# Layer-normed cross-attention with residual, followed by a token-shift gated feed-forward block

A Trainium2 kernel in raw Bass, and a series of changes to it. Each change is traced through the code, then its result is given.

Part1 projects the context to keys and values, splits them into high and low parts and stores them to DRAM scratch. Part2 handles 32 tiles of 256 tokens: it normalises x, projects queries, takes a softmax over 128 keys for eight head pairs, applies the output projection, and adds x and the bias in xr before storing to x1. Part3 normalises x1 in tiles of 512 tokens, mixes neighbouring tokens, and forms a squared-ReLU feed-forward gated by a sigmoid. The Tensor engine multiplies into PSUM banks, the Scalar engine makes the high parts, the Vector and GpSimd engines make the low parts, and the sync engine issues most of the DMAs. Semaphores with running counts, some given a head start by `sem_inc`, order the hand-overs between engines.

## The inputs

The reference program's inputs, by name, type and shape:

~~~text
x: float32 [4, 2048, 512]
ctx_1024: float32 [4, 128, 512]
mask_BxS2_bf1: bool [4, 128]
L0_xattn_Wq: float32 [512, 1024]
L0_xattn_bq: float32 [1024]
L0_xattn_Wk: float32 [512, 1024]
L0_xattn_bk: float32 [1024]
L0_xattn_Wv: float32 [512, 1024]
L0_xattn_bv: float32 [1024]
L0_xattn_Wo: float32 [1024, 512]
L0_xattn_bo: float32 [512]
L0_ffn_W_r: float32 [512, 512]
L0_ffn_W_k: float32 [512, 512]
L0_ffn_W_v: float32 [512, 512]
L0_ffn_mu_r: float32 [512]
L0_ffn_mu_k: float32 [512]
~~~

## The kernel

This version passes the check below. Parts that the changes do not touch are left out, as marked.

~~~python
import numpy as np
import concourse.bass as bass
from concourse import mybir
from contextlib import ExitStack
F32, F32R, U8 = mybir.dt.float32, mybir.dt.float32r, mybir.dt.uint8
ALU, ACT, AX = mybir.AluOpType, mybir.ActivationFunctionType, mybir.AxisListType
P = 128
B, S, D = 4, 2048, 512
KEYS, HEADS, DH = 128, 16, 64
HD = HEADS * DH
DC = D // P
PAIRS = HEADS // 2
TOK = 256
TT = TOK // P
TPB = S // TOK
TILES = B * TPB
N3 = 512
T3 = N3 // P
TPB3 = S // N3
SCALE = float(DH) ** -0.5
EPS = 1e-5
BIG = 3e38
ONE = 1
# ... lines 24 to 35 left out
    def statistics(dve, n):
        dve.wait_ge(xa_in, 16 * n + 16)
        for j in range(TT):
            nc.vector.bn_stats(st[:, j, :], xa[:, j, :]).then_inc(stats, 1)
        dve.drain()
        for j in range(TT):
            nc.vector.bn_aggr(mv[:, j, :], st[:, j, :]).then_inc(stats, 1)
        dve.wait_ge(stats, 2 * TT * n + 2 * TT)
        nc.vector.tensor_scalar(ve, mv[:, :, 1], EPS, None, ALU.add).then_inc(var_ready, 1)
# ... lines 45 to 49 left out
    def rstd_newton(dve, n):
        dve.wait_ge(ln_y0, 2 * n + 2)
        dve.wait_ge(xn_ready, TT * n)
        nc.vector.tensor_tensor(ya, y0, y0, ALU.mult).then_inc(newton, 1)
        dve.wait_ge(newton, 3 * n + 1)
        nc.vector.tensor_tensor(ya, ya, ve, ALU.mult).then_inc(newton, 1)
        dve.wait_ge(newton, 3 * n + 2)
        nc.vector.tensor_scalar(ya, ya, -0.5, 1.5, ALU.mult, ALU.add).then_inc(newton, 1)
        dve.wait_ge(newton, 3 * n + 3)
        nc.vector.tensor_tensor(rstd, ya, y0, ALU.mult).then_inc(rstd_step, 1)
        dve.wait_ge(rstd_step, n + 1)
        nc.vector.scalar_tensor_tensor(nmr, mv[:, :, 0], -1.0, rstd, ALU.mult, ALU.mult).then_inc(rstd_ready, 1)
    def normalise(act, n, j):
        if j == 0:
            act.wait_ge(rstd_ready, n + 1)
            act.wait_ge(xt_done, 2 * n)
        nc.scalar.activation(xn[:, j, :], xa[:, j, :], ACT.Identity, bias=nmr[:, j:j + 1],
                             scale=rstd[:, j:j + 1]).then_inc(xn_ready, 1)
    return statistics, rsqrt_seed, rstd_newton, normalise
def part1(nc, t, d):
    with ExitStack() as ctx:
        def sb(name, shape, dt=F32):
            return ctx.enter_context(nc.sbuf_tensor(name, shape, dt))
        def sem(name):
            return ctx.enter_context(nc.semaphore(name))
# ... lines 75 to 91 left out
        ps = [ctx.enter_context(nc.psum_tensor(f"p1_{i}", [P, 512], F32)) for i in range(8)]
# ... lines 93 to 113 left out
        with nc.Block() as block:
            @block.sync
            def _(sp):
# ... lines 117 to 125 left out
                for i, (src, _, _) in enumerate(jobs):
# ... lines 127 to 130 left out
                    if i == 1:
                        sp.dma_start(bk_col[:, :], d["bk"].rearrange("(c p) -> p c", p=P), allow_slow_non_contiguous=True).then_inc(small_in, 16)
                        sp.dma_start(t["bq_col"][:, :], d["bq"].rearrange("(c p) -> p c", p=P), allow_slow_non_contiguous=True).then_inc(small_in, 16)
                        sp.dma_start(t["bo_row"][:, :], d["bo"].partition_broadcast(P)).then_inc(small_in, 16)
                    if i == 4:
# ... lines 136 to 142 left out
            @block.scalar
            def _(act):
                nc.scalar.preload_act_table_set("natural_log_exp_and_others")
                def weight_hi(i):
                    raw_ready(act, i)
                    nc.scalar.activation(jobs[i][1], raw[i % 3], ACT.Identity).then_inc(w_hi, 1)
                def store(to_h, to_l, i, hi, lo):
                    act.wait_ge(lo, i + 1)
                    act.wait_ge(hi, i + 1)
                    act.dma_start(to_h, kout_h[:, i % 4, :].bitcast(F32)).then_inc(kv_out[i % 4], 16)
                    act.dma_start(to_l, kout_l[:, i % 4, :].bitcast(F32)).then_inc(kv_out[i % 4], 16)
                def store_keys(c):
                    store(d["k_h"][:, c, :], d["k_l"][:, c, :], c, k_hi, k_lo)
                def store_values(i):
                    b, n = i % B, slice(i // B * 512, i // B * 512 + 512)
                    store(d["v_h"][:, b, n], d["v_l"][:, b, n], i, v_hi, v_lo)
                weight_hi(0)
                for c in range(DC):
                    act.wait_ge(ctx_t, c + 1)
                    nc.scalar.activation(c_h[:, c, :], ps[4 + c][:, :], ACT.Identity).then_inc(c_hi, 1)
                weight_hi(1)
                rsqrt_seed(act, 0)
# ... lines 165 to 169 left out
                for c in range(PAIRS):
                    act.wait_ge(k_mm, c + 1)
                    if c >= 4:
                        act.wait_ge(kv_out[c % 4], 32)
                    nc.scalar.activation(kout_h[:, c % 4, :], ps[c % 4][:, :], ACT.Identity,
                                         bias=bk_col[:, c:c + 1]).then_inc(k_hi, 1)
                    if c:
                        store_keys(c - 1)
# ... lines 178 to 180 left out
                for i in range(2 * B):
                    act.wait_ge(v_f, i + 1)
                    act.wait_ge(kv_out[i % 4], 32 * (PAIRS // 4 + i // 4))
                    nc.scalar.activation(kout_h[:, i % 4, :], v32[:, i % 2, :], ACT.Identity).then_inc(v_hi, 1)
                    if i:
                        store_values(i - 1)
# ... lines 187 to 189 left out
                for i in range(4):
                    act.wait_ge(kv_out[i], 32 * (PAIRS + 2 * B) // 4)
            @block.gpsimd
            def _(pool):
                nc.gpsimd.memset(kout_h[:, 0:2, :].bitcast(F32), 0.0).then_inc(filled, 1)
                nc.gpsimd.memset(kout_l[:, 0:2, :].bitcast(F32), 1.0).then_inc(filled, 1)
                for i, (_, th, tl) in enumerate(jobs):
                    pool.wait_ge(w_hi, i + 1)
                    nc.gpsimd.tensor_tensor(tl[:, 0:2, :], raw[i % 3][:, 0:2, :], th[:, 0:2, :], ALU.subtract).then_inc(wlo_pool, 1)
# ... lines 199 to 218 left out
                def weight_lo(i):
                    dve.wait_ge(w_hi, i + 1)
                    nc.vector.tensor_tensor(jobs[i][2][:, 2:4, :], raw[i % 3][:, 2:4, :], jobs[i][1][:, 2:4, :],
                                            ALU.subtract).then_inc(wlo_dve, 1)
# ... lines 223 to 291 left out
def part2(nc, t, d):
    with ExitStack() as ctx:
        def sb(name, shape, dt=F32):
            return ctx.enter_context(nc.sbuf_tensor(name, shape, dt))
        def sem(name):
            return ctx.enter_context(nc.semaphore(name))
        def bank(name):
            return ctx.enter_context(nc.psum_tensor(name, [P, 512], F32))
# ... lines 300 to 334 left out
        AHEAD = 2
        x_t = d["x"].rearrange("(n j p) d -> n p j d", p=P, j=TT)
        x1_t = d["x1"].rearrange("(n j p) d -> n p j d", p=P, j=TT)
        def steps(eng, step):
            step(0, 0, 0, first=True, opens=True)
            with eng.Fori(0, B - 1) as b:
                with eng.Fori(0, (TPB - 2) // 2) as i:
                    step(b * TPB + i * 2 + 1, b, 1)
                    step(b * TPB + i * 2 + 2, b, 0)
                step(b * TPB + (TPB - 1), b, 1, switch=True)
                step(b * TPB + TPB, b + 1, 0, opens=True)
            with eng.Fori(0, (TPB - 4) // 2) as i:
                step(i * 2 + (B - 1) * TPB + 1, B - 1, 1)
                step(i * 2 + (B - 1) * TPB + 2, B - 1, 0)
            step(TILES - 3, B - 1, 1, third_next=False)
            step(TILES - 2, B - 1, 0, third_next=False, after_next=False)
            step(TILES - 1, B - 1, 1, third_next=False, after_next=False, next_tile=False)
# ... lines 352 to 355 left out
        KG, KK, VV = 2, 6, 4
        HALF = [slice(0, PAIRS // 2), slice(PAIRS // 2, PAIRS)]
        with nc.Block() as block:
            @block.sync
            def _(sp):
# ... lines 361 to 378 left out
                def load_x(n, to, s):
                    sp.dma_start(to[:, :, :], x_t[n]).then_inc(s, 16)
# ... lines 381 to 401 left out
                def store(R):
                    sp.wait_ge(x1_done, TT * R + TT + ONE)
                    sp.dma_start(x1_t[R], xr[:, :, :]).then_inc(x1_out, 16)
                def step(T, b, odd, switch=False, opens=False, third_next=True, after_next=True, next_tile=True, first=False):
                    if opens:
                        sp.wait_ge(exp_done, PAIRS * T + AHEAD)
# ... lines 408 to 411 left out
                    if not first:
                        sp.wait_ge(x1_out, T * 16)
                        load_x(T - 1, xr, xr_in)
                    max_row(T, 1)
# ... lines 416 to 421 left out
                    if not next_tile:
                        sp.wait_ge(g_mm, PAIRS * TILES)
                        sp.wait_ge(q_mm, PAIRS * TILES)
                        sp.wait_ge(xt_done, 2 * TILES)
                        x1_first = d["x1"].rearrange("(n j p) d -> n p j d", p=P, j=T3)[0]
                        sp.dma_start(t["rows"][:, :, :], x1_first).then_inc(next_in, 16)
# ... lines 428 to 443 left out
                    if switch:
                        sp.wait_ge(pv_mm, PAIRS * T + PAIRS + AHEAD)
                        load_v(b + 1, 1)
                steps(sp, step)
                sp.wait_ge(x1_out, TILES * 16)
                load_x(TILES - 1, xr, xr_in)
                for j in range(TT):
                    sp.wait_ge(x1_done, TT * (TILES - 1) + j + 1 + ONE)
                    sp.dma_start(x1_t[TILES - 1][:, j, :], xr[:, j, :]).then_inc(x1_out, 16)
                sp.wait_ge(x1_out, TILES * 16 + 32)
                sp.wait_ge(next_in, 64)
            @block.tensor
            def _(pe):
                def transposes(n, k, bank=pg):
                    if k == 0:
                        pe.wait_ge(xn_ready, TT * n + TT)
# ... lines 460 to 464 left out
                def query(n, p, odd):
# ... lines 466 to 473 left out
                    last.then_inc(q_mm, 1)
                def guard(n, p, batches=None):
                    if batches is not None and p % (PAIRS // 2) == 0:
                        pe.wait_ge(kg_in[p // (PAIRS // 2)], 16 * KG * batches)
# ... lines 478 to 482 left out
                    last.then_inc(g_mm, 1)
                def max_transpose(n, half, bank=pg):
                    for j in range(TT):
                        last = nc.tensor.transpose(bank[0:PAIRS, j * P:(j + 1) * P],
# ... lines 487 to 551 left out
                pe.wait_ge(v_set, 2)
                def step(T, b, odd, switch=False, opens=False, third_next=True, after_next=True, next_tile=True, first=False):
                    for p in range(PAIRS):
                        scores(T, p, b)
                        if p == PAIRS - 1 and not first:
                            output(T - 1, p)
                        between_maxima(T, p, after_next, next_tile)
                        if next_tile:
                            query(T + 1, p, 1 - odd)
                        if 0 < p < PAIRS - 1 and not first:
                            output(T - 1, p)
                        bank_pg_read(T, p, after_next, next_tile)
                        if p:
                            if next_tile:
                                guard(T + 1, p - 1, b + 2 if switch else None)
                            values(T, p - 1, b)
                        else:
                            guard(T, PAIRS - 1)
                            if not first:
                                values(T - 1, PAIRS - 1, None)
                                output(T - 1, 0)
# ... lines 573 to 577 left out
            def _(act):
                nc.scalar.preload_act_table_set("natural_log_exp_and_others")
                act.sem_inc(exp_done, AHEAD)
                act.sem_inc(inv0_done, ONE)
                def x_hi(n, k, odd, bank=pg):
                    if not (type(n) is int and n < 3):
                        act.wait_ge(x1_done, TT * (n - 3) + ONE)
                    if not (type(n) is int and n == 0):
                        act.wait_ge(xl_done, 2 * n + k - 1)
                    act.wait_ge(xt_done, 2 * n + k + 1)
                    nc.scalar.activation(x_h[:, odd, 2 * k:2 * k + 2, :].rearrange("p c n -> p (c n)"), bank[:, :], ACT.Identity)
                    nc.scalar.activation(stage[:, k, :], bank[:, :], ACT.Identity).then_inc(xh_done, 1)
                def q_hi(n, p):
                    act.wait_ge(q_mm, PAIRS * n + p + 1)
                    nc.scalar.activation(q_h[:, p, :], pq[p % 2][:, 0:TOK], ACT.Identity,
                                         bias=t["bq_col"][:, p:p + 1]).then_inc(qh_done, 1)
                def max_hi(n, half, bank=pg):
                    act.wait_ge(maxt_mm, 2 * n + half + 1)
                    nc.scalar.activation(nmax_t[:, half, :], bank[0:PAIRS, 0:TOK], ACT.Identity).then_inc(maxt_done, 1)
                def exponentials(T, p, b, col):
                    if p == 0:
                        act.wait_ge(mb_in[col], 16 * b + 16)
                    act.wait_ge(s_mm, PAIRS * T + p + 1)
                    act.wait_ge(pv_mm, PAIRS * T + p - 2 + 1 + AHEAD)
                    nc.scalar.activation(e32[:, p % 2, :], psc[:, :], ACT.Exp, bias=mb[:, col:col + 1], scale=SCALE)
                    nc.scalar.activation(e_h[:, p % 2, :], psc[:, :], ACT.Exp, bias=mb[:, col:col + 1],
                                         scale=SCALE).then_inc(exp_done, 1)
                def sum_inverse_seed(T, p):
                    act.wait_ge(inv0_done, PAIRS * T + p + ONE)
                    act.wait_ge(pv_mm, PAIRS * T + p + 1 + AHEAD)
                    nc.scalar.activation(lnz[DH:P, :], px[p % 2][DH:P, 0:TOK], ACT.Ln)
                    nc.scalar.activation(lnz[0:DH, :], px[p % 2][0:DH, TOK:2 * TOK], ACT.Ln).then_inc(lnz_done, 1)
                    act.wait_ge(lnz_done, PAIRS * T + p + 1)
                    act.wait_ge(o_done, PAIRS * T + p - 2 + 1 + AHEAD)
                    nc.scalar.activation(inv0[:, p % 2, :], lnz[:, :], ACT.Exp, scale=-1.0).then_inc(inv0_done, 1)
                def o_hi(T, p):
                    act.wait_ge(o_done, PAIRS * T + p + 1 + AHEAD)
                    nc.scalar.activation(o_h[:, p, :], o32[:, p % 2, :], ACT.Identity).then_inc(oh_done, 1)
                def y_copy(R, last=False):
                    act.wait_ge(x1_done, TT * R + ONE)
                    act.wait_ge(xl_done, 2 * TILES if last else 2 * R + 8)
                    for j in range(TT):
                        act.wait_ge(y_mm, TT * R + j + 1)
                        nc.scalar.activation(stage[:, j, :], py[j][:, :], ACT.Identity).then_inc(y_read, 1)
                for k in range(2):
                    x_hi(0, k, 0, py[k])
                for p in range(PAIRS):
                    q_hi(0, p)
                    if p == 0:
                        rsqrt_seed(act, 1)
                    if p == 1:
                        normalise(act, 1, 0)
                        normalise(act, 1, 1)
                    if p in (4, 5):
                        x_hi(1, p - 4, 1, px[p - 4])
                max_hi(0, 0, psc)
                rsqrt_seed(act, 2)
                def step(T, b, odd, switch=False, opens=False, third_next=True, after_next=True, next_tile=True, first=False):
                    for p in range(PAIRS):
                        for at in behind(T, p, 2, first):
                            sum_inverse_seed(*at)
                        exponentials(T, p, b, 0 if opens else 1)
                        if p == 1:
                            max_hi(T, 1)
                        if p == 5 and next_tile:
                            max_hi(T + 1, 0)
                        if after_next and p in (4, 6):
                            x_hi(T + 2, p // 2 - 2, odd)
                        if p == PAIRS - 1 and not first:
                            y_copy(T - 1, not after_next)
                        if third_next and p == PAIRS - 1:
                            rsqrt_seed(act, T + 3)
                        if next_tile:
                            q_hi(T + 1, p)
                        for at in behind(T, p, 3, first):
                            o_hi(*at)
                        if after_next and p in (1, 2):
                            normalise(act, T + 2, p - 1)
                steps(act, step)
                for p in (PAIRS - 2, PAIRS - 1):
                    sum_inverse_seed(TILES - 1, p)
                    o_hi(TILES - 1, p - 1)
                o_hi(TILES - 1, PAIRS - 1)
            @block.gpsimd
            def _(pool):
                pool.sem_inc(ol_done, AHEAD)
                def e_lo(T, p):
                    pool.wait_ge(exp_done, PAIRS * T + p + 1 + AHEAD)
                    nc.gpsimd.tensor_tensor(e_l[:, p % 2, :], e32[:, p % 2, :], e_h[:, p % 2, :], ALU.subtract).then_inc(el_done, 1)
                def o_lo(T, p):
                    pool.wait_ge(oh_done, PAIRS * T + p + 1)
                    nc.gpsimd.tensor_tensor(o_l[:, p, :], o32[:, p % 2, :], o_h[:, p, :], ALU.subtract).then_inc(ol_done, 1)
                def x_lo(n, k, odd):
                    pool.wait_ge(xh_done, 2 * n + k + 1)
                    nc.gpsimd.tensor_tensor(x_l[:, odd, 2 * k:2 * k + 2, :].rearrange("p c n -> p (c n)"), stage[:, k, :],
                                            x_h[:, odd, 2 * k:2 * k + 2, :].rearrange("p c n -> p (c n)"), ALU.subtract).then_inc(xl_done, 1)
                def residual(R):
                    pool.wait_ge(xb_done, R + 1)
                    for j in range(TT):
                        pool.wait_ge(y_read, TT * R + j + 1 + ONE)
                        nc.gpsimd.tensor_tensor(xr[:, j, :], stage[:, j, :], xr[:, j, :], ALU.add).then_inc(x1_done, 1)
                def add_bo(R):
                    pool.wait_ge(xr_in, 16 * R + 16)
                    nc.gpsimd.tensor_tensor(xr[:, :, :], xr[:, :, :], t["bo_row"][:, :].unsqueeze(1).broadcast_to([P, TT, D]),
                                            ALU.add).then_inc(xb_done, 1)
                x_lo(0, 0, 0)
                x_lo(0, 1, 0)
# ... lines 685 to 688 left out
                x_lo(1, 1, 1)
                def step(T, b, odd, switch=False, opens=False, third_next=True, after_next=True, next_tile=True, first=False):
                    for p in range(PAIRS):
                        e_lo(T, p)
                        for at in behind(T, p, 3, first):
                            o_lo(*at)
                        if after_next and p in (4, 6):
                            x_lo(T + 2, (p - 4) // 2, odd)
                        if p == 3 and not first:
                            add_bo(T - 1)
                        if p == PAIRS - 1 and not first:
                            residual(T - 1)
                steps(pool, step)
                for p in range(PAIRS - 3, PAIRS):
                    o_lo(TILES - 1, p)
                add_bo(TILES - 1)
            @block.vector
            def _(dve):
                nc.vector.memset(kg[0:DH, :, 1, :].bitcast(F32), 0.0)
                nc.vector.memset(kg[DH:P, :, 0, :].bitcast(F32), 0.0).then_inc(kg_set, 1)
                dve.sem_inc(pv_mm, AHEAD)
                dve.sem_inc(o_done, AHEAD)
                dve.sem_inc(x1_done, ONE)
# ... lines 712 to 720 left out
                def maxima(n, p):
                    dve.wait_ge(g_mm, PAIRS * n + p + 1)
                    nc.vector.tensor_reduce(nmax[:, :, 2 * p:2 * p + 2],
                                            pg[:, :].rearrange("p (j h k) -> p j h k", j=TT, h=2),
                                            axis=AX.X, op=ALU.max, negate=True).then_inc(max_done, 1)
                def divide(T, p):
                    g = PAIRS * T + p
                    dve.wait_ge(inv0_done, g + 1 + ONE)
                    dve.wait_ge(ol_done, g - 2 + 1 + AHEAD)
                    nc.vector.tensor_tensor(res0[DH:P, :], px[p % 2][DH:P, 0:TOK], inv0[DH:P, p % 2, :], ALU.mult)
                    nc.vector.tensor_tensor(res0[0:DH, :], px[p % 2][0:DH, TOK:2 * TOK], inv0[0:DH, p % 2, :], ALU.mult).then_inc(norm_step, 1)
                    dve.wait_ge(norm_step, 2 * g + 1)
                    nc.vector.scalar_tensor_tensor(ninv[:, :], res0[:, :], 2.0, inv0[:, p % 2, :],
                                                   ALU.subtract, ALU.mult).then_inc(norm_step, 1)
                    dve.wait_ge(norm_step, 2 * g + 2)
                    nc.vector.scalar_tensor_tensor(o32[0:DH, p % 2, :], px[p % 2][0:DH, 0:TOK], -1.0, ninv[DH:P, :],
                                                   ALU.mult, ALU.mult)
                    nc.vector.scalar_tensor_tensor(o32[DH:P, p % 2, :], px[p % 2][DH:P, TOK:2 * TOK], -1.0, ninv[0:DH, :],
                                                   ALU.mult, ALU.mult).then_inc(o_done, 1)
# ... lines 740 to 746 left out
                statistics(dve, 2)
                def step(T, b, odd, switch=False, opens=False, third_next=True, after_next=True, next_tile=True, first=False):
                    for p in range(PAIRS):
                        if p == 0:
                            maxima(T, PAIRS - 1)
                        for at in behind(T, p, 2, first):
                            divide(*at)
                        if next_tile:
                            q_lo(T + 1, p)
                        if p and next_tile:
                            maxima(T + 1, p - 1)
                        if third_next and p == 6:
                            statistics(dve, T + 3)
                        if after_next and p == 0:
                            rstd_newton(dve, T + 2)
                steps(dve, step)
                divide(TILES - 1, PAIRS - 2)
                divide(TILES - 1, PAIRS - 1)
                dve.wait_ge(xb_done, TILES)
                for j in range(TT):
                    dve.wait_ge(y_mm, TT * (TILES - 1) + j + 1)
                    nc.vector.tensor_tensor(xr[:, j, :], py[j][:, :], xr[:, j, :], ALU.add).then_inc(x1_done, 1)
def part3(nc, t, d):
    with ExitStack() as ctx:
        def sb(name, shape, dt=F32):
            return ctx.enter_context(nc.sbuf_tensor(name, shape, dt))
        def sem(name):
            return ctx.enter_context(nc.semaphore(name))
        def bank(name):
            return ctx.enter_context(nc.psum_tensor(name, [P, 512], F32))
        W = ("W_k", "W_r", "W_v")
# ... lines 778 to 790 left out
        m_l = {"r": sb("mr_l", [P, DC, N3], F32R), "k": sb("mk_l", [P, DC, N3], F32R)}
        rl, a32 = sb("rl", [P, 2, N3]), sb("a32", [P, 2, N3])
        a_h, a_l = sb("a_h", [P, DC, N3], F32R), sb("a_l", [P, DC, N3], F32R)
        gate = sb("gate", [P, T3, D])
        res = sb("res", [P, T3, D])
        pt, pk, pr = [bank("pt0"), bank("pt1")], [bank("pk0"), bank("pk1")], [bank(f"pr{i}") for i in range(4)]
        wbanks = pk + pr + pr + pt
        mu_in = sem("mu_in")
        wt_mm, wh_done, wl_done = sem("wt_mm"), sem("wh_done"), sem("wl_done")
        stats, var_ready, y0_done, newton, rstd_done, power_set = (sem(n) for n in (
            "stats3", "var3_ready", "y03_done", "newton3", "rstd3_done", "power_set"))
        x1_in = [sem(f"x1_in{i}") for i in range(TPB3)]
        xn_done, xt_mm, xt_cp, carry, dx_done = sem("xn3_done"), sem("xt_mm"), sem("xt_cp"), sem("carry"), sem("dx_done")
# ... lines 804 to 808 left out
        LAST = B * TPB3 - 1
        def steps(eng, step):
            with eng.Fori(0, B - 1) as b:
                for i in range(TPB3):
                    step(b * TPB3 + i, i)
            for i in range(TPB3):
                step((B - 1) * TPB3 + i, i)
        with nc.Block() as block:
            @block.sync
            def _(sp):
                sp.dma_start(mu["r"][:, :], d["mu_r"].rearrange("(c p) -> p c", p=P), allow_slow_non_contiguous=True).then_inc(mu_in, 16)
                sp.dma_start(mu["k"][:, :], d["mu_k"].rearrange("(c p) -> p c", p=P), allow_slow_non_contiguous=True).then_inc(mu_in, 16)
                for i in (1, 2):
                    sp.dma_start(x1[i][:, :, :], x1_t[i]).then_inc(x1_in[i], 16)
                def step(n, i):
                    if not (type(n) is int and n + 3 > LAST):
                        sp.wait_ge(res_done, n * T3 + ONE)
                        sp.dma_start(x1[(i + 3) % TPB3][:, :, :], x1_t[n + 3]).then_inc(x1_in[(i + 3) % TPB3], 16)
                    sp.wait_ge(res_done, n * T3 + T3 + ONE)
                    sp.dma_start(out_t[n], res[:, :, :]).then_inc(out_st, 16)
                steps(sp, step)
                sp.wait_ge(out_st, 16 * (LAST + 1) + 16)
            @block.tensor
            def _(pe):
                def weight(n):
                    if n >= 10:
                        pe.wait_ge(xt_cp, DC)
                    elif n >= 6:
                        pe.wait_ge(wl_done, n - 3)
                    for o in range(DC):
                        last = nc.tensor.transpose(wbanks[n][:, o * P:(o + 1) * P],
                                                   wraw[:, n // DC, o, (n % DC) * P:(n % DC + 1) * P], ident[:, :])
                    last.then_inc(wt_mm, 1)
                def transposes(n):
                    for c in range(DC):
                        if c < 2:
                            pe.wait_ge(xt_cp, DC * n)
                        else:
                            pe.wait_ge(xt_cp, DC * n + c - 1)
                        for j in range(T3):
                            if c == 0:
                                pe.wait_ge(xn_done, T3 * n + j + 1)
                            last = nc.tensor.transpose(pt[c % 2][:, j * P:(j + 1) * P], xn[:, j, c * P:(c + 1) * P], ident[:, :])
                        last.then_inc(xt_mm, 1)
                for n in range(6):
                    weight(n)
                transposes(0)
                for n in range(6, DC * len(W)):
                    weight(n)
                pe.wait_ge(wl_done, DC)
                def step(n, i):
                    for c in range(DC):
                        pe.wait_ge(rl_done, DC * n + c - 2 + 1 + 2)
                        if c == 0:
                            pe.wait_ge(ml_done, 2 * DC * n + DC)
                        for k in range(DC):
                            last = split_passes(nc, pk[c % 2][:, :], w_h["W_k"][:, k, c * P:(c + 1) * P],
                                                w_l["W_k"][:, k, c * P:(c + 1) * P], m_h["k"][:, k, :], m_l["k"][:, k, :],
                                                k == 0, k == DC - 1)
                        last.then_inc(k_mm, 1)
                    for j in range(T3):
                        if j == 0:
                            pe.wait_ge(gv_done, T3 * n + ONE)
                            if i == 0:
                                pe.wait_ge(wl_done, DC * len(W))
                            pe.wait_ge(ml_done, 2 * DC * n + 2 * DC)
                        w = slice(j * P, (j + 1) * P)
                        for k in range(DC):
                            last = split_passes(nc, pr[j][:, :], m_h["r"][:, k, w], m_l["r"][:, k, w],
                                                w_h["W_r"][:, k, :], w_l["W_r"][:, k, :], k == 0, k == DC - 1)
                        last.then_inc(r_mm, 1)
# ... lines 880 to 892 left out
            def _(act):
                nc.scalar.preload_act_table_set("sigmoid_and_others")
                act.sem_inc(rl_done, 2)
                def weight_hi(n):
                    act.wait_ge(wt_mm, n + 1)
                    nc.scalar.activation(w_h[W[n // DC]][:, n % DC, :], wbanks[n][:, :], ACT.Identity).then_inc(wh_done, 1)
                def normalise(n, buf, j):
                    if j == 0:
                        act.wait_ge(rstd_done, n + 1)
                        act.wait_ge(xt_mm, DC * n)
                    nc.scalar.activation(xn[:, j, :], x1[buf][:, j, :], ACT.Identity, bias=nmr[:, j:j + 1],
                                         scale=rstd[:, j:j + 1]).then_inc(xn_done, 1)
                def xt_copy(n):
                    act.wait_ge(carry, n + 1)
                    for c in range(DC):
                        act.wait_ge(xt_mm, DC * n + c + 1)
                        nc.scalar.activation(xt[:, c, 1:1 + N3], pt[c % 2][:, :], ACT.Identity).then_inc(xt_cp, 1)
                def mix_hi(n, which):
                    name = "kr"[which]
                    for c in range(DC):
                        at = 2 * DC * n + DC * which + c
                        act.wait_ge(mix_done, at + 1)
                        nc.scalar.activation(m_h[name][:, c, :], mix[:, c % 2, :], ACT.Identity).then_inc(mh_done, 1)
                for n in range(3):
                    weight_hi(n)
                for j in range(T3):
                    normalise(0, 0, j)
                for n in range(3, 6):
                    weight_hi(n)
                xt_copy(0)
                mix_hi(0, 0)
                for n in range(6, DC * len(W)):
                    weight_hi(n)
                mix_hi(0, 1)
                def step(n, i):
                    more = not (type(n) is int and n == LAST)
                    for c in range(DC):
                        act.wait_ge(k_mm, DC * n + c + 1)
                        act.wait_ge(al_done, DC * n + c - 2 + 1 + 2)
                        nc.scalar.activation(rl[:, c % 2, :], pk[c % 2][:, :], ACT.Relu).then_inc(rl_done, 1)
                        act.wait_ge(rl_done, DC * n + c + 1 + 2)
                        nc.scalar.activation(a_h[:, c, :], rl[:, c % 2, :], ACT.Square).then_inc(ah_done, 1)
                        if more:
                            normalise(n + 1, (i + 1) % TPB3, c)
                    for j in range(T3):
                        act.wait_ge(r_mm, T3 * n + j + 1)
                        nc.scalar.activation(gate[:, j, :], pr[j][:, :], ACT.Sigmoid).then_inc(gate_done, 1)
                    if more:
                        xt_copy(n + 1)
                        mix_hi(n + 1, 0)
                        mix_hi(n + 1, 1)
                steps(act, step)
            @block.gpsimd
            def _(pool):
                def differences(n):
                    pool.wait_ge(ml_done, 2 * DC * n)
                    for c in range(DC):
                        pool.wait_ge(xt_cp, DC * n + c + 1)
                        nc.gpsimd.tensor_tensor(dx[:, c, :], xt[:, c, 1:1 + N3], xt[:, c, 0:N3], ALU.subtract).then_inc(dx_done, 1)
                def rsqrt_seed(n):
                    pool.wait_ge(var_ready, n + 1)
                    nc.gpsimd.tensor_tensor(y0[:, :], ve[:, :], power[:, :], ALU.pow).then_inc(y0_done, 1)
                nc.gpsimd.memset(power[:, :], -0.5).then_inc(power_set, 1)
                pool.wait_ge(power_set, 1)
                rsqrt_seed(0)
                differences(0)
                rsqrt_seed(1)
                def step(n, i):
                    if not (type(n) is int and n + 2 > LAST):
                        rsqrt_seed(n + 2)
                    if not (type(n) is int and n == LAST):
                        differences(n + 1)
                    for j in range(T3):
                        pool.wait_ge(gv_done, T3 * n + j + 1 + ONE)
                        nc.gpsimd.tensor_tensor(res[:, j, :], res[:, j, :], x1[i][:, j, :], ALU.add).then_inc(res_done, 1)
                steps(pool, step)
            @block.vector
            def _(dve):
# ... lines 971 to 975 left out
                def statistics(n, buf):
                    loads = (n - buf) * (16 // TPB3) + 16
                    dve.wait_ge(x1_in[buf], loads)
                    for j in range(T3):
                        nc.vector.bn_stats(st[:, j, :], x1[buf][:, j, :]).then_inc(stats, 1)
                    dve.drain()
                    for j in range(T3):
                        nc.vector.bn_aggr(mv[:, j, :], st[:, j, :]).then_inc(stats, 1)
                    dve.wait_ge(stats, 2 * T3 * n + 2 * T3)
                    nc.vector.tensor_scalar(ve[:, :], mv[:, :, 1], EPS, None, ALU.add).then_inc(var_ready, 1)
                def rstd_newton(n):
                    dve.wait_ge(y0_done, n + 1)
                    nc.vector.tensor_tensor(ya[:, :], y0[:, :], y0[:, :], ALU.mult).then_inc(newton, 1)
                    dve.wait_ge(newton, 4 * n + 1)
                    nc.vector.tensor_tensor(ya[:, :], ya[:, :], ve[:, :], ALU.mult).then_inc(newton, 1)
                    dve.wait_ge(newton, 4 * n + 2)
                    nc.vector.tensor_scalar(ya[:, :], ya[:, :], -0.5, 1.5, ALU.mult, ALU.add).then_inc(newton, 1)
                    dve.wait_ge(newton, 4 * n + 3)
                    nc.vector.tensor_tensor(rstd[:, :], ya[:, :], y0[:, :], ALU.mult).then_inc(newton, 1)
                    dve.wait_ge(newton, 4 * n + 4)
                    nc.vector.scalar_tensor_tensor(nmr[:, :], mv[:, :, 0], -1.0, rstd[:, :], ALU.mult, ALU.mult).then_inc(rstd_done, 1)
                def weight_lo(n):
                    dve.wait_ge(wh_done, n + 1)
                    nc.vector.tensor_tensor(w_l[W[n // DC]][:, n % DC, :], wbanks[n][:, :], w_h[W[n // DC]][:, n % DC, :],
                                            ALU.subtract).then_inc(wl_done, 1)
                statistics(0, 0)
                weight_lo(0)
                rstd_newton(0)
                for n in range(1, 6):
                    weight_lo(n)
                def keep_last(n, first_of_batch):
                    dve.wait_ge(dx_done, DC * n)
                    if first_of_batch:
                        nc.vector.memset(xt[:, :, 0:1], 0.0).then_inc(carry, 1)
                    else:
                        nc.vector.tensor_copy(xt[:, :, 0:1], xt[:, :, N3:N3 + 1]).then_inc(carry, 1)
                def mixes(n, which):
                    name = "kr"[which]
                    if which:
                        dve.wait_ge(r_mm, T3 * n)
                    else:
                        dve.wait_ge(k_mm, DC * n)
                    def lo(c):
                        at = 2 * DC * n + DC * which + c
                        dve.wait_ge(mh_done, at + 1)
                        nc.vector.tensor_tensor(m_l[name][:, c, :], mix[:, c % 2, :], m_h[name][:, c, :], ALU.subtract).then_inc(ml_done, 1)
                    for c in range(DC):
                        if which == 0:
                            dve.wait_ge(dx_done, DC * n + c + 1)
                        if c >= 2:
                            lo(c - 2)
                        if not (type(n) is int and n == 0 and which == 0 and c < 2):
                            dve.wait_ge(ml_done, 2 * DC * n + DC * which + c - 1)
                        nc.vector.scalar_tensor_tensor(mix[:, c % 2, :], dx[:, c, :], mu[name][:, c:c + 1], xt[:, c, 0:N3],
                                                       ALU.mult, ALU.add).then_inc(mix_done, 1)
                    lo(DC - 2)
                    lo(DC - 1)
                dve.wait_ge(mu_in, 32)
                keep_last(0, True)
                mixes(0, 0)
                for n in range(6, DC * len(W)):
                    weight_lo(n)
                mixes(0, 1)
                dve.wait_ge(xn_done, T3)
                statistics(1, 1)
                rstd_newton(1)
                def step(n, i):
                    for c in range(DC):
                        dve.wait_ge(rl_done, DC * n + c + 1 + 2)
                        nc.vector.tensor_tensor(a32[:, c % 2, :], rl[:, c % 2, :], rl[:, c % 2, :], ALU.mult).then_inc(a32_done, 1)
                        dve.wait_ge(a32_done, DC * n + c + 1)
                        dve.wait_ge(ah_done, DC * n + c + 1)
                        nc.vector.tensor_tensor(a_l[:, c, :], a32[:, c % 2, :], a_h[:, c, :], ALU.subtract).then_inc(al_done, 1)
                    if not (type(n) is int and n + 2 > LAST):
                        dve.wait_ge(xn_done, T3 * n + 2 * T3)
                        statistics(n + 2, (i + 2) % TPB3)
                        rstd_newton(n + 2)
                    if not (type(n) is int and n == LAST):
                        keep_last(n + 1, i == TPB3 - 1)
                        mixes(n + 1, 0)
                        mixes(n + 1, 1)
                    for j in range(T3):
                        if j == 0:
                            dve.wait_ge(out_st, 16 * n + 16)
                        dve.wait_ge(v_mm, T3 * n + j + 1)
                        nc.vector.tensor_tensor(res[:, j, :], pr[j][:, :], gate[:, j, :], ALU.mult).then_inc(gv_done, 1)
                steps(dve, step)
def build(nc, x, ctx, mask, Wq, bq, Wk, bk, Wv, bv, Wo, bo, W_r, W_k, W_v, mu_r, mu_k, ident, ramp, ramp_col, out):
# ... lines 1064 to 1066 left out
    d["x1"] = nc.dram_tensor("x1_scratch", [B * S, D], F32).ap()
    d["fill"] = nc.dram_tensor("fill_scratch", [2, 2 * 512], F32).ap()
    for n in ("k_h", "k_l"):
        d[n] = nc.dram_tensor(f"{n}_scratch", [P, PAIRS, B * KEYS], F32).ap()
    for n in ("v_h", "v_l"):
        d[n] = nc.dram_tensor(f"{n}_scratch", [P, B, HD], F32).ap()
    with ExitStack() as c:
        def sb(name, shape, dt=F32):
            return c.enter_context(nc.sbuf_tensor(name, shape, dt))
# ... lines 1076 to 1080 left out
        for n in ("xa_in", "xt_done", "stats", "var_ready", "ln_y0", "newton", "rstd_step", "rstd_ready", "xn_ready"):
            t[n] = c.enter_context(nc.semaphore(n))
        with ExitStack() as c2:
            def sb2(name, shape, dt=F32):
                return c2.enter_context(nc.sbuf_tensor(name, shape, dt))
# ... lines 1086 to 1091 left out
_INS = ['x', 'ctx_1024', 'mask_BxS2_bf1', 'L0_xattn_Wq', 'L0_xattn_bq', 'L0_xattn_Wk', 'L0_xattn_bk', 'L0_xattn_Wv',
        'L0_xattn_bv', 'L0_xattn_Wo', 'L0_xattn_bo', 'L0_ffn_W_r', 'L0_ffn_W_k', 'L0_ffn_W_v', 'L0_ffn_mu_r', 'L0_ffn_mu_k']
def kernel(**inputs):
# ... lines 1095 to 1099 left out
    given += [("ident", np.eye(P, dtype=np.float32)), ("ramp", np.tile(down, (P, 1))), ("ramp_col", down[:, None].copy())]
    arrays, args = {}, []
    for name, a in given:
        arrays[f"in_{name}_dram"] = a
        args.append(nc.dram_tensor(f"in_{name}_dram", a.shape, mybir.dt.from_np(a.dtype), kind="ExternalInput").ap())
    args.append(nc.dram_tensor("out_0_dram", (B, S, D), F32, kind="ExternalOutput").ap())
# ... lines 1106 to 1109 left out
~~~

## The check

Each version is built for the chip and then run in the instruction-level simulator with its race detector on. The run must end, and the outputs must be finite and agree with the reference within bounds. A version can fail by a data race (a PSUM bank conflict among them), a semaphore race, a deadlock, NaN or inf, wrong values, a read of memory that it has not written, or a refusal by the build. The simulator fills memory that was never written with NaN and refuses most reads of bytes that still belong to an earlier tile.

## Change 1, to the kernel above

~~~diff
--- before.py
+++ after.py
@@ -794,7 +794,7 @@
         gate = sb("gate", [P, T3, D])
         res = sb("res", [P, T3, D])
         pt, pk, pr = [bank("pt0"), bank("pt1")], [bank("pk0"), bank("pk1")], [bank(f"pr{i}") for i in range(4)]
-        wbanks = pk + pr + pr + pt
+        wbanks = pk + pr + pr + pk
         mu_in = sem("mu_in")
         wt_mm, wh_done, wl_done = sem("wt_mm"), sem("wh_done"), sem("wl_done")
         stats, var_ready, y0_done, newton, rstd_done, power_set = (sem(n) for n in (
@@ -824,15 +824,20 @@
                     if not (type(n) is int and n + 3 > LAST):
                         sp.wait_ge(res_done, n * T3 + ONE)
                         sp.dma_start(x1[(i + 3) % TPB3][:, :, :], x1_t[n + 3]).then_inc(x1_in[(i + 3) % TPB3], 16)
-                    sp.wait_ge(res_done, n * T3 + T3 + ONE)
-                    sp.dma_start(out_t[n], res[:, :, :]).then_inc(out_st, 16)
+                    if type(n) is int and n == LAST:
+                        for j in range(T3):
+                            sp.wait_ge(res_done, n * T3 + j + 1 + ONE)
+                            sp.dma_start(out_t[n][:, j, :], res[:, j, :]).then_inc(out_st, 16)
+                    else:
+                        sp.wait_ge(res_done, n * T3 + T3 + ONE)
+                        sp.dma_start(out_t[n], res[:, :, :]).then_inc(out_st, 16)
                 steps(sp, step)
-                sp.wait_ge(out_st, 16 * (LAST + 1) + 16)
+                sp.wait_ge(out_st, 16 * (LAST + T3) + 16)
             @block.tensor
             def _(pe):
                 def weight(n):
                     if n >= 10:
-                        pe.wait_ge(xt_cp, DC)
+                        pe.wait_ge(wl_done, n - 9)
                     elif n >= 6:
                         pe.wait_ge(wl_done, n - 3)
                     for o in range(DC):
@@ -913,16 +918,14 @@
                         at = 2 * DC * n + DC * which + c
                         act.wait_ge(mix_done, at + 1)
                         nc.scalar.activation(m_h[name][:, c, :], mix[:, c % 2, :], ACT.Identity).then_inc(mh_done, 1)
-                for n in range(3):
+                for n in range(5):
                     weight_hi(n)
                 for j in range(T3):
                     normalise(0, 0, j)
-                for n in range(3, 6):
+                for n in range(5, DC * len(W)):
                     weight_hi(n)
                 xt_copy(0)
                 mix_hi(0, 0)
-                for n in range(6, DC * len(W)):
-                    weight_hi(n)
                 mix_hi(0, 1)
                 def step(n, i):
                     more = not (type(n) is int and n == LAST)
@@ -1001,7 +1004,7 @@
                 statistics(0, 0)
                 weight_lo(0)
                 rstd_newton(0)
-                for n in range(1, 6):
+                for n in range(1, DC * len(W)):
                     weight_lo(n)
                 def keep_last(n, first_of_batch):
                     dve.wait_ge(dx_done, DC * n)
@@ -1032,12 +1035,10 @@
                     lo(DC - 1)
                 dve.wait_ge(mu_in, 32)
                 keep_last(0, True)
-                mixes(0, 0)
-                for n in range(6, DC * len(W)):
-                    weight_lo(n)
-                mixes(0, 1)
                 dve.wait_ge(xn_done, T3)
                 statistics(1, 1)
+                mixes(0, 0)
+                mixes(0, 1)
                 rstd_newton(1)
                 def step(n, i):
                     for c in range(DC):
~~~

The change moves the last two weight transposes of part3 to the pk banks, reorders the weight and mix prologue on the Scalar and Vector engines, and splits the last output store. Two things are to be checked: whether weight(10) and weight(11) overwrite pk only after weight_lo(0) and weight_lo(1), and whether transposes(0) can reach its xt_cp counts given the order of weight_hi and xt_copy(0).

`wbanks[10]` and `wbanks[11]` are now pk0 and pk1, which weight(0) and weight(1) fill first. weight(10) and weight(11) execute `pe.wait_ge(wl_done, n - 9)`, waits for 1 and 2. The first two increments of wl_done come from weight_lo(0) and weight_lo(1), the last readers of those banks, and each has waited for its weight_hi through `dve.wait_ge(wh_done, n + 1)`. The reuse of pk is ordered.

On the Tensor engine `for n in range(6):` brings wt_mm to 6, and transposes(0) follows. Its c = 0 and c = 1 ask for xt_cp 0; c = 2 executes `pe.wait_ge(xt_cp, DC * n + c - 1)`, a wait for 1. xt_copy(0) raises xt_cp, and the Scalar engine now issues `for n in range(5, DC * len(W)):` ahead of it.

weight_hi(5) is served by wt_mm 6. weight_hi(6) waits for 7, and the seventh increment belongs to weight(6), which stands behind transposes(0). The Tensor engine waits for xt_copy(0), xt_copy(0) waits behind weight_hi(6), and weight_hi(6) waits for the Tensor engine: a deadlock.

Verdict: it deadlocks.

Result: the version deadlocked.

~~~text
DeadlockException: Deadlock detected!
simulate(): machine quiescent with 57 timeline(s) still parked — deadlock:
  core 0 I-11337: parked on SemWait { wait: SyncWait { sync_type: semaphore, id: 176, ant_name: Some("wt_mm"), wait_mode: sem_ge_imm, wait_value: Some(7), wait_reg: None }, receive_overhead_ns: 8 }
  core 0 I-11339: parked on DeviceAcquire { device: Engine { engine: Activation, component: WAIT_STAGE }, role: OTHER, parts: DeviceParts { mask: 65535, mode: 0 } }
  core 0 I-11341: parked on DeviceAcquire { device: Engine { engine: Activation, component: WAIT_STAGE }, role: OTHER, parts: DeviceParts { mask: 65535, mode: 0 } }
  core 0 I-11343: parked on DeviceAcquire { device: Engine { engine: Activation, component: WAIT_STAGE }, role: OTHER, parts: DeviceParts { mask: 65535, mode: 0 } }
[cut]
~~~

## Change 2, to the kernel above

~~~diff
--- before.py
+++ after.py
@@ -146,16 +146,18 @@
                 def weight_hi(i):
                     raw_ready(act, i)
                     nc.scalar.activation(jobs[i][1], raw[i % 3], ACT.Identity).then_inc(w_hi, 1)
-                def store(to_h, to_l, i, hi, lo):
+                def store(parts, at_h, at_l, i, hi, lo):
                     act.wait_ge(lo, i + 1)
                     act.wait_ge(hi, i + 1)
-                    act.dma_start(to_h, kout_h[:, i % 4, :].bitcast(F32)).then_inc(kv_out[i % 4], 16)
-                    act.dma_start(to_l, kout_l[:, i % 4, :].bitcast(F32)).then_inc(kv_out[i % 4], 16)
+                    act.dma_start(parts[0][at_h], kout_h[:, i % 4, :].bitcast(F32)).then_inc(kv_out[i % 4], 16)
+                    act.dma_start(parts[1][at_l], kout_l[:, i % 4, :].bitcast(F32)).then_inc(kv_out[i % 4], 16)
                 def store_keys(c):
-                    store(d["k_h"][:, c, :], d["k_l"][:, c, :], c, k_hi, k_lo)
+                    at = (slice(None), c, slice(None))
+                    store((d["k_h"], d["k_l"]), at, at, c, k_hi, k_lo)
                 def store_values(i):
-                    b, n = i % B, slice(i // B * 512, i // B * 512 + 512)
-                    store(d["v_h"][:, b, n], d["v_l"][:, b, n], i, v_hi, v_lo)
+                    half, b = i // B, i % B
+                    at = (slice(None), b, slice(half * 512, half * 512 + 512))
+                    store((d["v_h"], d["v_l"]), at, at, i, v_hi, v_lo)
                 weight_hi(0)
                 for c in range(DC):
                     act.wait_ge(ctx_t, c + 1)
@@ -447,10 +449,8 @@
                 steps(sp, step)
                 sp.wait_ge(x1_out, TILES * 16)
                 load_x(TILES - 1, xr, xr_in)
-                for j in range(TT):
-                    sp.wait_ge(x1_done, TT * (TILES - 1) + j + 1 + ONE)
-                    sp.dma_start(x1_t[TILES - 1][:, j, :], xr[:, j, :]).then_inc(x1_out, 16)
-                sp.wait_ge(x1_out, TILES * 16 + 32)
+                store(TILES - 1)
+                sp.wait_ge(x1_out, TILES * 16 + 16)
                 sp.wait_ge(next_in, 64)
             @block.tensor
             def _(pe):
@@ -658,6 +658,7 @@
                     sum_inverse_seed(TILES - 1, p)
                     o_hi(TILES - 1, p - 1)
                 o_hi(TILES - 1, PAIRS - 1)
+                y_copy(TILES - 1, True)
             @block.gpsimd
             def _(pool):
                 pool.sem_inc(ol_done, AHEAD)
@@ -702,6 +703,7 @@
                 for p in range(PAIRS - 3, PAIRS):
                     o_lo(TILES - 1, p)
                 add_bo(TILES - 1)
+                residual(TILES - 1)
             @block.vector
             def _(dve):
                 nc.vector.memset(kg[0:DH, :, 1, :].bitcast(F32), 0.0)
@@ -762,10 +764,6 @@
                 steps(dve, step)
                 divide(TILES - 1, PAIRS - 2)
                 divide(TILES - 1, PAIRS - 1)
-                dve.wait_ge(xb_done, TILES)
-                for j in range(TT):
-                    dve.wait_ge(y_mm, TT * (TILES - 1) + j + 1)
-                    nc.vector.tensor_tensor(xr[:, j, :], py[j][:, :], xr[:, j, :], ALU.add).then_inc(x1_done, 1)
 def part3(nc, t, d):
     with ExitStack() as ctx:
         def sb(name, shape, dt=F32):
~~~

The change passes the key and value store targets as index tuples and ends part2's last tile with y_copy, residual and store in place of the Vector engine's additions. Two things are to be checked: whether the tuples select the same slices of k_h, k_l, v_h and v_l, and whether y_read, x1_done and x1_out reach the counts waited for at tile TILES - 1.

`d["k_h"][:, c, :]` indexes with a full slice, c and a full slice, and `at = (slice(None), c, slice(None))` is that same tuple. For values, `half, b = i // B, i % B` gives b = 1 and columns 512 to 1023 at i = 5, as the old expression did. `parts[0]` is paired with kout_h and `parts[1]` with kout_l, so the four targets are unchanged.

y_copy(31, True) waits for x1_done 63, which is the start of 1 plus two from each of residual(0) to residual(30), so stage has been read. It waits for xl_done 64, which y_copy(30) in the last step already demanded. Its copies follow y_mm 63 and 64.

residual(31) needs xb_done 32, raised by the add_bo just before it, and y_read 64 and 65. These keep the `+ ONE` of the loop, where residual(30) asks for 63 after 62 copies, so two more copies suffice. Its additions lift x1_done to 65, the `TT * R + TT + ONE` of store. x1_out was waited for at 512; store adds 16, and 528 is the final wait.

Verdict: it passes the check.

Result: the version passed the check.

## Change 3, on top of change 2

~~~diff
--- before.py
+++ after.py
@@ -591,9 +591,9 @@
                     act.wait_ge(q_mm, PAIRS * n + p + 1)
                     nc.scalar.activation(q_h[:, p, :], pq[p % 2][:, 0:TOK], ACT.Identity,
                                          bias=t["bq_col"][:, p:p + 1]).then_inc(qh_done, 1)
-                def max_hi(n, half, bank=pg):
+                def max_hi(n, half):
                     act.wait_ge(maxt_mm, 2 * n + half + 1)
-                    nc.scalar.activation(nmax_t[:, half, :], bank[0:PAIRS, 0:TOK], ACT.Identity).then_inc(maxt_done, 1)
+                    nc.scalar.activation(nmax_t[:, half, :], pg[0:PAIRS, 0:TOK], ACT.Identity).then_inc(maxt_done, 1)
                 def exponentials(T, p, b, col):
                     if p == 0:
                         act.wait_ge(mb_in[col], 16 * b + 16)
@@ -619,18 +619,19 @@
                     for j in range(TT):
                         act.wait_ge(y_mm, TT * R + j + 1)
                         nc.scalar.activation(stage[:, j, :], py[j][:, :], ACT.Identity).then_inc(y_read, 1)
-                for k in range(2):
-                    x_hi(0, k, 0, py[k])
+                x_hi(0, 0, 0)
+                x_hi(0, 1, 0)
                 for p in range(PAIRS):
-                    q_hi(0, p)
-                    if p == 0:
+                    if p == 1:
                         rsqrt_seed(act, 1)
-                    if p == 1:
+                    if p == 2:
                         normalise(act, 1, 0)
                         normalise(act, 1, 1)
-                    if p in (4, 5):
-                        x_hi(1, p - 4, 1, px[p - 4])
-                max_hi(0, 0, psc)
+                    if p in (4, 6):
+                        x_hi(1, p // 2 - 2, 1)
+                    if p == 5:
+                        max_hi(0, 0)
+                    q_hi(0, p)
                 rsqrt_seed(act, 2)
                 def step(T, b, odd, switch=False, opens=False, third_next=True, after_next=True, next_tile=True, first=False):
                     for p in range(PAIRS):
~~~

The change makes the Scalar engine's part2 prologue read pg in every x_hi and max_hi call, and reorders those calls among the q_hi calls. Two things are to be checked: whether the Tensor engine's prologue transposes write the same bank that x_hi and max_hi read, and whether the new order of waits on xt_done, maxt_mm and q_mm fits the order in which the Tensor engine raises them.

The kernel's Scalar engine takes tile 0's transposes with `x_hi(0, k, 0, py[k])`, tile 1's from px and the first maxima from psc, each after a wait on a count that the Tensor engine raises. The diff changes no line of the Tensor engine, so its prologue transposes still fill py, px and psc. `x_hi(0, 0, 0)` now takes the default `bank=pg`. For n = 0 both `if` tests skip their waits, `act.wait_ge(xt_done, 2 * n + k + 1)` is met at 1, and the activation reads `bank[:, :]`, all of pg.

maxima reads pg only after g_mm, so guard's scores go there, but those need tile 0's queries, which are made from the x_h that this activation is to write. Nothing of part2 is in pg yet. `ps` in part1 held eight banks of [P, 512] F32, all of PSUM, so pg still carries part1's bytes. The simulator refuses that read, and a chip would build x_h from part1's leftovers.

`x_hi(0, 0, 0)` comes before every reordered q_hi and max_hi, so their waits are not what decides.

Verdict: it reads memory that it has not written, or goes out of bounds.

Result: the version read memory that it had not written, or went out of bounds.

~~~text
RuntimeError: Attempt to read data for psum tensor pg (id: 16) accessed memory that's potentially conflicting with
  - p1_7 (line 92, 
~~~

## Change 4, to the kernel above

~~~diff
--- before.py
+++ after.py
@@ -794,7 +794,7 @@
         gate = sb("gate", [P, T3, D])
         res = sb("res", [P, T3, D])
         pt, pk, pr = [bank("pt0"), bank("pt1")], [bank("pk0"), bank("pk1")], [bank(f"pr{i}") for i in range(4)]
-        wbanks = pk + pr + pr + pt
+        wbanks = pk + pr + pr + pk
         mu_in = sem("mu_in")
         wt_mm, wh_done, wl_done = sem("wt_mm"), sem("wh_done"), sem("wl_done")
         stats, var_ready, y0_done, newton, rstd_done, power_set = (sem(n) for n in (
@@ -824,15 +824,20 @@
                     if not (type(n) is int and n + 3 > LAST):
                         sp.wait_ge(res_done, n * T3 + ONE)
                         sp.dma_start(x1[(i + 3) % TPB3][:, :, :], x1_t[n + 3]).then_inc(x1_in[(i + 3) % TPB3], 16)
-                    sp.wait_ge(res_done, n * T3 + T3 + ONE)
-                    sp.dma_start(out_t[n], res[:, :, :]).then_inc(out_st, 16)
+                    if type(n) is int and n == LAST:
+                        for j in range(T3):
+                            sp.wait_ge(res_done, n * T3 + j + 1 + ONE)
+                            sp.dma_start(out_t[n][:, j, :], res[:, j, :]).then_inc(out_st, 16)
+                    else:
+                        sp.wait_ge(res_done, n * T3 + T3 + ONE)
+                        sp.dma_start(out_t[n], res[:, :, :]).then_inc(out_st, 16)
                 steps(sp, step)
-                sp.wait_ge(out_st, 16 * (LAST + 1) + 16)
+                sp.wait_ge(out_st, 16 * (LAST + T3) + 16)
             @block.tensor
             def _(pe):
                 def weight(n):
                     if n >= 10:
-                        pe.wait_ge(xt_cp, DC)
+                        pe.wait_ge(wl_done, n - 9)
                     elif n >= 6:
                         pe.wait_ge(wl_done, n - 3)
                     for o in range(DC):
@@ -850,12 +855,10 @@
                                 pe.wait_ge(xn_done, T3 * n + j + 1)
                             last = nc.tensor.transpose(pt[c % 2][:, j * P:(j + 1) * P], xn[:, j, c * P:(c + 1) * P], ident[:, :])
                         last.then_inc(xt_mm, 1)
-                for n in range(6):
+                for n in range(DC * len(W)):
                     weight(n)
                 transposes(0)
-                for n in range(6, DC * len(W)):
-                    weight(n)
-                pe.wait_ge(wl_done, DC)
+                pe.wait_ge(wl_done, DC * len(W))
                 def step(n, i):
                     for c in range(DC):
                         pe.wait_ge(rl_done, DC * n + c - 2 + 1 + 2)
@@ -869,8 +872,6 @@
                     for j in range(T3):
                         if j == 0:
                             pe.wait_ge(gv_done, T3 * n + ONE)
-                            if i == 0:
-                                pe.wait_ge(wl_done, DC * len(W))
                             pe.wait_ge(ml_done, 2 * DC * n + 2 * DC)
                         w = slice(j * P, (j + 1) * P)
                         for k in range(DC):
@@ -913,16 +914,14 @@
                         at = 2 * DC * n + DC * which + c
                         act.wait_ge(mix_done, at + 1)
                         nc.scalar.activation(m_h[name][:, c, :], mix[:, c % 2, :], ACT.Identity).then_inc(mh_done, 1)
-                for n in range(3):
+                for n in range(5):
                     weight_hi(n)
                 for j in range(T3):
                     normalise(0, 0, j)
-                for n in range(3, 6):
+                for n in range(5, DC * len(W)):
                     weight_hi(n)
                 xt_copy(0)
                 mix_hi(0, 0)
-                for n in range(6, DC * len(W)):
-                    weight_hi(n)
                 mix_hi(0, 1)
                 def step(n, i):
                     more = not (type(n) is int and n == LAST)
@@ -1001,7 +1000,7 @@
                 statistics(0, 0)
                 weight_lo(0)
                 rstd_newton(0)
-                for n in range(1, 6):
+                for n in range(1, DC * len(W)):
                     weight_lo(n)
                 def keep_last(n, first_of_batch):
                     dve.wait_ge(dx_done, DC * n)
@@ -1032,12 +1031,10 @@
                     lo(DC - 1)
                 dve.wait_ge(mu_in, 32)
                 keep_last(0, True)
-                mixes(0, 0)
-                for n in range(6, DC * len(W)):
-                    weight_lo(n)
-                mixes(0, 1)
                 dve.wait_ge(xn_done, T3)
                 statistics(1, 1)
+                mixes(0, 0)
+                mixes(0, 1)
                 rstd_newton(1)
                 def step(n, i):
                     for c in range(DC):
~~~

The change puts the last two weight transposes in pk, runs all weight transposes of part3 before transposes(0) and all weight_hi and weight_lo calls before the mixes, and splits the last output store. Two things are to be checked: whether the wl_done waits order each reuse of pk and pr after its weight_lo read, and whether statistics(1, 1), moved ahead of the mixes, overwrites ve and mv only after rstd_newton(0) has read them.

`wbanks` lists pk0, pk1, pr0 to pr3, pr0 to pr3, pk0, pk1. weight(6) to weight(9) execute `pe.wait_ge(wl_done, n - 3)`, counts 3 to 6, given by weight_lo(2) to weight_lo(5), which read pr0 to pr3. weight(10) and weight(11) wait for 1 and 2, given by the readers of pk0 and pk1. Each weight_lo has waited for its weight_hi, so both readers are finished. `pe.wait_ge(wl_done, DC * len(W))` then covers all twelve before any step writes pk or pr. xt_copy(0) stands behind weight_hi(11), whose wt_mm of 12 is raised ahead of transposes(0), so no circle forms.

`dve.wait_ge(xn_done, T3)` precedes statistics(1, 1). normalise(0) runs only after rstd_done 1, which the last operation of rstd_newton(0) raises on reading mv. That operation had waited for newton 4, behind the read of ve, and for y0_done, behind GpSimd's read of ve. Both buffers are free.

The split store needs 16 as head start, 15 × 16 for tiles 0 to 14 and 4 × 16 for the last: 320, equal to `16 * (LAST + T3) + 16`.

Verdict: it passes the check.

Result: the version passed the check.

## Change 5, to the kernel above

~~~diff
--- before.py
+++ after.py
@@ -447,10 +447,8 @@
                 steps(sp, step)
                 sp.wait_ge(x1_out, TILES * 16)
                 load_x(TILES - 1, xr, xr_in)
-                for j in range(TT):
-                    sp.wait_ge(x1_done, TT * (TILES - 1) + j + 1 + ONE)
-                    sp.dma_start(x1_t[TILES - 1][:, j, :], xr[:, j, :]).then_inc(x1_out, 16)
-                sp.wait_ge(x1_out, TILES * 16 + 32)
+                store(TILES - 1)
+                sp.wait_ge(x1_out, TILES * 16 + 16)
                 sp.wait_ge(next_in, 64)
             @block.tensor
             def _(pe):
~~~

The change replaces the sync engine's two half stores of part2's last tile with one store(TILES - 1) and lowers the final x1_out wait by 16. Two things are to be checked: whether the x1_done count in store covers both of the Vector engine's additions into xr, and whether the final x1_out count is reached only when that whole store has landed.

store(31) executes `sp.wait_ge(x1_done, TT * R + TT + ONE)`, a wait for 62 + 2 + 1 = 65. x1_done holds 1 from `dve.sem_inc(x1_done, ONE)` and 62 from residual(0) to residual(30). The Vector engine's closing loop adds one increment with each of its two additions into xr, after `dve.wait_ge(xb_done, TILES)` and y_mm 63 and 64. So 65 is reached only with both halves of xr finished, and `sp.dma_start(x1_t[R], xr[:, :, :])` covers both.

The loop waits for x1_out `T * 16` before load_x(T - 1). At T = 1 that is 16, before tile 0 could have been stored, so the count has a head start of 16. The 31 stores of tiles 0 to 30 add 496, which makes the 512 of `sp.wait_ge(x1_out, TILES * 16)`.

store(31) adds 16 in one DMA, giving 528, exactly `TILES * 16 + 16`. The Trainium skill ("DMA: Bandwidth & Descriptors") says that only the full 16 means all data has landed, so the final wait ends with the whole tile in x1.

Verdict: it passes the check.

Result: the version passed the check.

## Change 6, on top of change 4

~~~diff
--- before.py
+++ after.py
@@ -794,7 +794,7 @@
         gate = sb("gate", [P, T3, D])
         res = sb("res", [P, T3, D])
         pt, pk, pr = [bank("pt0"), bank("pt1")], [bank("pk0"), bank("pk1")], [bank(f"pr{i}") for i in range(4)]
-        wbanks = pk + pr + pr + pk
+        wbanks = pk + pr + pr + pt
         mu_in = sem("mu_in")
         wt_mm, wh_done, wl_done = sem("wt_mm"), sem("wh_done"), sem("wl_done")
         stats, var_ready, y0_done, newton, rstd_done, power_set = (sem(n) for n in (
~~~

The change places the weight transposes 10 and 11 of part3 in the pt banks instead of pk. Two things are to be checked: whether the first writes of weight(10) and weight(11) into pt find no earlier contents still to be read, and whether transposes(0) writes pt only after weight_hi and weight_lo have read those two weights.

Entries 0 to 9 of `wbanks` are pk, pr and pr; entries 10 and 11 are now pt0 and pt1. In the Tensor engine's program weight(10) and weight(11) stand before transposes(0), so they are part3's first writers of pt. No earlier part3 contents wait there to be read, and this place holds.

The readers of pt0 are weight_hi(10) on the Scalar engine, after wt_mm 11, and weight_lo(10) on the Vector engine. transposes(0) follows weight(11) directly. For c = 0 it writes `pt[c % 2]`, which is pt0, after `pe.wait_ge(xt_cp, DC * n)`, a wait for 0, and after xn_done 1 to 4. The normalise(0) calls stand in front of weight_hi(5), and weight(9) already needed wl_done 6, hence weight_hi(5). So xn_done cannot hold the Tensor engine back.

`pe.wait_ge(wl_done, DC * len(W))` comes after transposes(0). Nothing orders its writes to pt0 with weight_hi(10)'s read. The Trainium skill ("PSUM — Partial Sum Buffer") calls two engines in one bank and quadrant at once a collision, and the weights may be overwritten unread: a data race.

Verdict: it fails with a data race.

Result: the version failed with a data race.

~~~text
PsumBankConflict: PSUM bank conflict (core 0): Activation READ(pt0) and the earlier PE WRITE(pt0) both use PSUM bank 0, partitions 0-31, and nothing orders them: the earlier instruction is PE instruction #8836 and engine Activation is only synchronized with PE instructions through #8828. Two engines may not access one 2048-byte PSUM bank within the same 32-partition quadrant at the same time, reads included and whether or not their bytes overlap (here partitions 0-127 on PE and 0-127 on Activation): the bank is one single-ported RAM per partition and the hardware does not arbitrate. On trn2 the NEFF runs to completion and NRT reports TRAINIUM_NC_ERROR_TYPE_PSUM_COLLISION (NRT_EXEC_COMPLETED_WITH_ERR, code 1004), a colliding read can return corrupted data and a colliding Activation or DVE write is mostly dropped; measured for every pairing of a PE write, an Activation read or write and a DVE read or write in one block, clean across quadrants and across banks. Order the two with a semaphore wait, or put them on different banks. (neuron-cc's scheduler fences such pairs, in a pass concourse does not run; Tile serializes the accesses to each PSUM bank.)
[cut]
~~~

## Change 7, on top of change 2

~~~diff
--- before.py
+++ after.py
@@ -449,8 +449,10 @@
                 steps(sp, step)
                 sp.wait_ge(x1_out, TILES * 16)
                 load_x(TILES - 1, xr, xr_in)
-                store(TILES - 1)
-                sp.wait_ge(x1_out, TILES * 16 + 16)
+                for j in range(TT):
+                    sp.wait_ge(x1_done, TT * (TILES - 1) + j + 1 + ONE)
+                    sp.dma_start(x1_t[TILES - 1][:, j, :], xr[:, j, :]).then_inc(x1_out, 16)
+                sp.wait_ge(x1_out, TILES * 16 + 32)
                 sp.wait_ge(next_in, 64)
             @block.tensor
             def _(pe):
@@ -658,7 +660,6 @@
                     sum_inverse_seed(TILES - 1, p)
                     o_hi(TILES - 1, p - 1)
                 o_hi(TILES - 1, PAIRS - 1)
-                y_copy(TILES - 1, True)
             @block.gpsimd
             def _(pool):
                 pool.sem_inc(ol_done, AHEAD)
@@ -703,7 +704,6 @@
                 for p in range(PAIRS - 3, PAIRS):
                     o_lo(TILES - 1, p)
                 add_bo(TILES - 1)
-                residual(TILES - 1)
             @block.vector
             def _(dve):
                 nc.vector.memset(kg[0:DH, :, 1, :].bitcast(F32), 0.0)
@@ -764,6 +764,10 @@
                 steps(dve, step)
                 divide(TILES - 1, PAIRS - 2)
                 divide(TILES - 1, PAIRS - 1)
+                dve.wait_ge(xb_done, TILES)
+                for j in range(TT):
+                    dve.wait_ge(y_mm, TT * (TILES - 1) + j + 1)
+                    nc.vector.tensor_tensor(xr[:, j, :], py[j][:, :], xr[:, j, :], ALU.add).then_inc(x1_done, 1)
 def part3(nc, t, d):
     with ExitStack() as ctx:
         def sb(name, shape, dt=F32):
~~~

The change returns part2's last tile to the Vector engine's additions from py and two half stores, removing the closing y_copy and residual calls. Two things are to be checked: whether the additions read xr only after add_bo(TILES - 1) and py only after its y_mm count, and whether x1_done and x1_out reach exactly the counts that the sync engine's closing waits name.

`dve.wait_ge(xb_done, TILES)` asks for 32. add_bo(T - 1) in the steps of tiles 1 to 31 gives 31, and the closing `add_bo(TILES - 1)` gives the 32nd, after its own wait for xr_in 512. So xr holds x plus bias of tile 31. Each addition then waits for `TT * (TILES - 1) + j + 1` on y_mm, 63 and 64, before it reads `py[j]`. Both inputs are complete when read.

load_x(31) stands behind x1_out 512, which includes store(30), and store(30) waited for x1_done 60 + 2 + 1 = 63. So 63 is reached before the additions start, made of the head start of 1 and residual(0) to residual(30). The additions for j = 0 and j = 1 raise 64 and 65, the values of `TT * (TILES - 1) + j + 1 + ONE`, and each half store follows its own half.

The removed residual(31) leaves no third increment, and the removed y_copy(31) served only that residual. Two half stores add 32 to 512, and 544 is `TILES * 16 + 32`.

Verdict: it passes the check.

Result: the version passed the check.
